# A change to a kernel

A Trainium2 kernel in raw Bass. Each change is traced through the code before it is run; then its result is given, and at the end why.

## The kernel

This version passes the check below. Parts that the changes do not touch are left out, as marked.

~~~python
from contextlib import ExitStack
import concourse.bass as bass
from concourse import mybir
F32 = mybir.dt.float32
I32 = mybir.dt.int32
ALU = mybir.AluOpType
ACT = mybir.ActivationFunctionType
X = mybir.AxisListType.X
P = 128
# ... lines 10 to 19 stand in the diff
    NODES = out.shape[0]
    NPAD = x.shape[0]
    NB = NPAD // P
    NG = NB // GROUP
    C = src_tiles.shape[0]
    NT = C * EIGHT
    HALF = C // 2
# ... lines 27 to 33 stand in the diff
        with eng.Fori(2, PAIRS) as i:
            yield "pair", i
        with eng.Fori(1, NG) as g:
            with eng.Fori(0, LEAD) as i:
                yield "pair", g * PAIRS + i
            yield "a", g - 1
            yield "pair", g * PAIRS + LEAD
# ... lines 41 to 49 stand in the diff
        return not isinstance(k, int) or 0 <= k < C
    table_src = nc.dram_tensor("table_src", [NPAD, 2 * D], F32).ap()
    table_dst = nc.dram_tensor("table_dst", [NPAD + P, 2 * D], F32).ap()
    tables = [None, nc.dram_tensor("table_1", [NPAD, D], F32).ap(), nc.dram_tensor("table_2", [NPAD, D], F32).ap()]
    with ExitStack() as ctx:
        def sb(name, shape, dt=F32):
            return ctx.enter_context(nc.sbuf_tensor(name, shape, dt))
        def sem(name):
            return ctx.enter_context(nc.semaphore(name))
        x_sb = sb("x_sb", [P, NB, D])
        xh = sb("xh", [P, NB, D])
        sums = [sb(f"sums{n}", [P, NPAD + P]) for n in range(2)]
# ... lines 62 to 70 left out
        part_i = sb("part_i", [P, 1], I32)
        part_f = sb("part_f", [P, 1])
        ident_i = sb("ident_i", [P, P], I32)
        ident = sb("ident", [P, P])
        ones = sb("ones", [P, 1])
        w_nodes = sb("w_nodes", [D + 1, 4 * D])
# ... lines 77 to 84 stand in the diff
        msg_one = sb("msg_one", [P, DX])
        total = sb("total", [P, GROUP])
        nmean = sb("nmean", [P, GROUP])
        xc = sb("xc", [P, GROUP, D])
        sq = sb("sq", [P, GROUP, D])
# ... lines 90 to 92 left out
        rroot = sb("rroot", [P, 2 * GROUP])
        staged_T = sb("staged_T", [P, GP])
        new_rows = sb("new_rows", [P, GROUP, D])
# ... lines 96 to 100 left out
        rows = [sb(f"rows{s}", [P, EIGHT, 2 * D]) for s in range(2)]
# ... lines 102 to 104 left out
        dstw = [sb(f"dstw{s}", [WIN, CE], I32) for s in range(2)]
        dtab = [sb(f"dtab{s}", [WIN, 2 * D]) for s in range(2)]
        hot_mem = [sb(f"hotT{s}", [P, CE]) for s in range(2)]
        hotT = [m[0:WIN, :] for m in hot_mem]
# ... lines 109 to 122 stand in the diff
        ps_w = [ctx.enter_context(nc.psum_tensor(f"ps_w{s}", [P, 512], F32)) for s in range(2)]
        ps_t = ctx.enter_context(nc.psum_tensor("ps_t", [P, 8, P], F32))
        x_in = [sem(f"x_in{g}") for g in range(NG)]
        weights_in, index_in = sem("weights_in"), sem("index_in")
        idx_in = [sem(f"idx_in{s}") for s in range(2)]
        edge_in = [sem(f"edge_in{s}") for s in range(2)]
        dtab_in = [sem(f"dtab_in{s}") for s in range(2)]
# ... lines 130 to 136 stand in the diff
        first_node_made = sem("first_node_made")
        late_made, stray_summed, flag_ready = sem("late_made"), sem("stray_summed"), sem("flag_ready")
        p_total, p_nmean, p_xc, p_sq, p_var, p_root_in, p_root, p_rroot = (
            sem(f"p_{n}") for n in "total nmean xc sq var root_in root rroot".split())
        h_made, xh_made, h_turned, hT_made = sem("h_made"), sem("xh_made"), sem("h_turned"), sem("hT_made")
        node_prod, copied_act, copied_dve = sem("node_prod"), sem("copied_act"), sem("copied_dve")
        hotT_made, z_ready, z_added = sem("hotT_made"), sem("z_ready"), sem("z_added")
        absd, expd, logd = sem("absd"), sem("expd"), sem("logd")
        gate_arg, gate_made, plus_made, msg_made = sem("gate_arg"), sem("gate_made"), sem("plus_made"), sem("msg_made")
        equal_made, hot_made, window_done, window_added = sem("equal_made"), sem("hot_made"), sem("window_done"), sem("window_added")
        class Taking:
            def __init__(self, name, per_layer):
                self.per_layer = per_layer
                (self.staged, self.turned, self.rows_turned, self.t_free, self.rows_free, self.rows_made, self.cnt, self.rcnt,
                 self.dpos, self.hnew, self.x1, self.total, self.nmean, self.xc, self.sq, self.var, self.root_in, self.root,
                 self.rroot, self.dinv, self.rd, self.scaled, self.biased) = (sem(f"{name}_{what}") for what in (
                     "staged turned rows_turned t_free rows_free rows_made cnt rcnt dpos hnew x1 total nmean xc sq var "
                     "root_in root rroot dinv rd scaled biased").split())
                self.stored = [sem(f"{name}_stored{n}") for n in range(1, 4)]
# ... lines 156 to 162 stand in the diff
                                                     sem("f_acc"))
        x_v = x.rearrange("(b p) d -> p b d", p=P)
        tsrc_v = table_src.rearrange("(b p) d -> p b d", p=P)
        tdst_v = table_dst[0:NPAD, :].rearrange("(b p) d -> p b d", p=P)
        table_v = [t.rearrange("(b p) d -> p b d", p=P) for t in tables[1:]]
        N_WEIGHTS, N_INDEX = 6, 3
        def along(a, n):
            return a.unsqueeze(2).to_broadcast([a.shape[0], a.shape[1], n])
        def across(a, k):
            return a.unsqueeze(1).to_broadcast([a.shape[0], k, a.shape[1]])
        def blocks(a, g):
            if isinstance(g, int):
                return a[:, g * GROUP:(g + 1) * GROUP, :]
            return a[:, bass.ds(g * GROUP, GROUP), :]
        def columns(a, g):
            return a[:, bass.ds(g * GROUP, GROUP)]
        def sums_of(layer, g, n):
# ... lines 180 to 189 stand in the diff
        block = ctx.enter_context(nc.Block())
        @block.sync
        def _(sp):
            sp.dma_start(blocks(x_sb, 0), blocks(x_v, 0)).then_inc(x_in[0], 16)
            sp.dma_start(w_nodes[:, :], W_nodes).then_inc(weights_in, 16)
            for g in range(1, NG):
                sp.dma_start(blocks(x_sb, g), blocks(x_v, g)).then_inc(x_in[g], 16)
            for to, of in ((w_edge[:, :], W_edge), (w_gcn[1][:, :], W1), (w_gcn[2][:, :], W2),
                           (b_gcn[1][:, :], b1.partition_broadcast(P)), (b_gcn[2][:, :], b2.partition_broadcast(P))):
                sp.dma_start(to, of).then_inc(weights_in, 16)
            for to, of in ((base_b[:, :], chunk_base.partition_broadcast(P)), (dst_i[:, :, :], dst_cols),
                           (ew_sb[:, :, :], ew_cols)):
                sp.dma_start(to, of).then_inc(index_in, 16)
            def load_idx(k, s):
                sp.dma_start(idx[s][:, :], src_tiles[bass.ds(k, 1), :, :].rearrange("a p j -> (a p) j"))\
                    .then_inc(idx_in[s], 16)
            def load_chunk(k, s):
                sp.dma_start(dstw[s][:, :], dst_rows[bass.ds(k, 1), :].rearrange("a e -> (a e)").partition_broadcast(WIN))\
# ... lines 208 to 223 stand in the diff
                if layer < 2:
                    sp.dma_start(blocks(table_v[layer], g), new_rows[:, :, :]).then_inc(F.stored[layer], 16)
                elif is_last(g):
                    n = NODES // P - g * GROUP
                    sp.dma_start(out[g * GP:g * GP + n * P, :].rearrange("(b p) d -> p b d", p=P), new_rows[:, 0:n, :])\
                        .then_inc(F.stored[layer], 16)
                    sp.dma_start(out[g * GP + n * P:NODES, :], new_rows[0:NODES % P, n, :]).then_inc(F.stored[layer], 16)
# ... lines 231 to 233 left out
            def free_rows(layer, g, F):
                sp.wait_ge(F.stored[layer], g * 16 + 16)
                sp.sem_inc(F.rows_free, 1)
            for F in (first_take, retake):
# ... lines 238 to 246 stand in the diff
                    for s in range(2):
# ... lines 248 to 254 stand in the diff
                            load_chunk(k, s)
                with sp.If(any_stray(sp)):
                    with sp.Fori(0, C) as c:
                        with sp.Fori(0, EIGHT) as j:
                            t = c * EIGHT + j
                            sp.wait_ge(f_next, t + (layer * (NT + 1) + 1))
                            sp.dma_start(idx[0][:, 0:1], src_tiles[bass.ds(c, 1), :, bass.ds(j, 1)]
                                         .rearrange("a p j -> (a p) j"), allow_slow_non_contiguous=True).then_inc(f_in, 16)
                            if layer == 0:
                                sp.dma_start(idx[1][:, 0:1], dst_tiles[bass.ds(c, 1), :, bass.ds(j, 1)]
                                             .rearrange("a p j -> (a p) j"), allow_slow_non_contiguous=True).then_inc(f_in, 16)
                                sp.dma_start(edge_sb[0][:, 0:P], edge_T[:, bass.ds(t * P, P)]).then_inc(f_in, 16)
# ... lines 267 to 269 left out
                    sp.wait_ge(retaken, layer + 1)
                store_rows(layer, NG - 1, first_take)
                if layer < 2:
                    free_rows(layer, NG - 1, first_take)
            sp.wait_ge(first_take.stored[2], 16 * (NG + 1))
        @block.gpsimd
# ... lines 276 to 285 stand in the diff
            for g in range(NG):
                pool.wait_ge(h_made, g + 1)
                pool.tensor_tensor(blocks(xh, g), blocks(x_sb, g), new_rows[:, :, :], ALU.add).then_inc(xh_made, 1)
# ... lines 289 to 295 stand in the diff
                    if what != "pair":
                        continue
                    for s in range(2):
                        k = i * 2 + s
                        pool.wait_ge(idx_in[s], i * 16 + 16 * (layer * HALF + 1))
                        if is_at_least(i, 1):
                            if layer == 0:
                                pool.wait_ge(z_added, k * 4 - 4)
                            else:
                                pool.wait_ge(window_done, k + (layer * C - 1))
# ... lines 306 to 309 left out
                with pool.If(any_stray(pool)):
                    with pool.Fori(0, NT) as t:
                        if layer == 0:
                            pool.wait_ge(f_in, t * 48 + 48)
                            pool.sem_inc(gathers_let, 1)
                            gather(rows[0][:, 0, :], table_src, idx[0][:, 0:1]).then_inc(f_rows, 16)
                            gather(rows[1][:, 0, :], table_dst, idx[1][:, 0:1]).then_inc(f_rows, 16)
# ... lines 317 to 320 left out
                    pool.wait_ge(retaken, layer + 1)
                    pool.wait_ge(retake.stored[layer], 16 * (NG - 1))
        @block.scalar
# ... lines 324 to 353 stand in the diff
                act.wait_ge(expd, k + 1)
# ... lines 355 to 361 stand in the diff
                if is_chunk(k - 2):
                    gates(k - 2, s)
            act.preload_act_table_set("natural_log_exp_and_others")
            def stage(layer, g, F):
                n = F.count(layer, g)
                act.wait_ge(F.turned, n)
# ... lines 368 to 374 stand in the diff
                act.wait_ge(F.xc, F.count(0, g))
                act.activation(sq[:, :, :], xc[:, :, :], ACT.Square).then_inc(F.sq, 1)
# ... lines 377 to 379 left out
            def begin_sums(layer, g, F):
                act.wait_ge(F.rows_turned, F.count(layer, g) + 1)
                act.activation(sums_of(layer + 1, g, D), ps_t[0:D, 0:GROUP, :].rearrange("d b n -> d (b n)"), ACT.Copy)\
                    .then_inc(F.t_free, 1)
# ... lines 384 to 401 stand in the diff
                act.sem_inc(F.t_free, 1)
            for what, i in schedule(act):
                if what == "pair":
# ... lines 405 to 410 left out
            with act.If(any_stray(act)):
                with act.Fori(0, NT) as t:
                    act.wait_ge(f_z2, t + 1)
                    act.activation(az[0][:, 0, :, :], z[0][:, 0, :, :], ACT.Abs).then_inc(f_abs, 1)
                    act.wait_ge(f_abs, t + 1)
                    act.activation(az[0][:, 0, :, :], az[0][:, 0, :, :], ACT.Exp, scale=-1.0).then_inc(f_exp, 1)
                    act.wait_ge(f_exp, t + 1)
                    act.activation(az[0][:, 0, :, :], az[0][:, 0, :, :], ACT.Ln, bias=1.0).then_inc(f_log, 1)
# ... lines 419 to 440 stand in the diff
                    if g >= 1:
                        pe.wait_ge(hT_made, g)
                    for j in range(GROUP):
                        last = pe.transpose(ps_t[0:D, j, :], new_rows[:, j, :], ident[:, :])
# ... lines 445 to 465 stand in the diff
            def products(k, s, i):
                pe.wait_ge(edge_in[s], i * 16 + 16)
                pe.wait_ge(dtab_in[s], i * 16 + 16)
                pe.wait_ge(hotT_made, k + 1)
                for q in range(4):
                    if is_at_least(k, 1):
                        pe.wait_ge(z_added, k * 4 + (q - 3))
                    for j in (2 * q, 2 * q + 1):
                        to = ps_z[:, q, (j % 2) * 2 * D:(j % 2 + 1) * 2 * D]
                        pe.matmul(to, edge_sb[s][:, j * P:(j + 1) * P], w_edge[:, :], start=True, stop=False)
                        last = pe.matmul(to, hotT[s][:, j * P:(j + 1) * P], dtab[s][:, :], start=False, stop=True)
                    last.then_inc(z_ready, 1)
            def window(K, s, rows_of, width):
                pe.wait_ge(hot_made, K + 1)
                if is_at_least(K, 2):
                    pe.wait_ge(window_added, K - 1)
                for j in range(EIGHT):
                    last = pe.matmul(ps_w[s][0:width, 0:WIN], rows_of[:, j, :], hot[s][:, j, :],
# ... lines 484 to 494 stand in the diff
                    pe.wait_ge(f_hot, n + (layer * NT * NB + 1))
                    pe.matmul(ps_w[0][0:DX, 0:P], msg_one[:, :], hot_one, start=True, stop=True).then_inc(f_sum, 1)
            def turn_sums(layer, g, F):
# ... lines 498 to 500 left out
                for j in range(GROUP):
                    if layer == 0:
                        last = pe.transpose(ps_t[:, j, 0:DX], staged_T[0:DX, j * P:(j + 1) * P], ident[0:DX, 0:DX])
                    else:
                        last = pe.matmul(ps_t[:, j, 0:D], staged_T[0:D, j * P:(j + 1) * P], w_gcn[layer][:, :],
                                         start=True, stop=True)
                last.then_inc(F.turned, 1)
            def turn_rows(layer, g, F):
                pe.wait_ge(F.rows_made, F.count(layer, g))
                for j in range(GROUP):
                    last = pe.transpose(ps_t[0:D, j, :], new_rows[:, j, :], ident[:, :])
                last.then_inc(F.rows_turned, 1)
# ... lines 513 to 524 stand in the diff
                pe.sem_inc(F.turned, 1)
                pe.sem_inc(F.rows_turned, 1)
            pe.wait_ge(flag_ready, 1)
            for what, i in schedule(pe):
                if what == "pair":
# ... lines 530 to 535 left out
            with pe.If(any_stray(pe)):
                with pe.Fori(0, NT) as t:
                    pe.wait_ge(f_in, t * 48 + 48)
                    pe.matmul(ps_z[:, 0, 0:2 * D], edge_sb[0][:, 0:P], w_edge[:, :], start=True, stop=True)\
# ... lines 540 to 546 stand in the diff
                    if what == "pair":
                        for s in range(2):
                            pe.wait_ge(rows_in[s], i * (16 * EIGHT) + (layer * HALF + 1) * 16 * EIGHT)
                            window(i * 2 + (layer * C + s), s, rows1[s], D)
                    else:
                        take(layer, i, first_take, what)
                with pe.If(any_stray(pe)):
# ... lines 554 to 568 stand in the diff
            dve.memset(msg_one[:, :], 0.0)
            dve.wait_ge(ints_made, 3)
# ... lines 571 to 574 left out
            def p_center(g):
                dve.wait_ge(x_in[g], 16)
                dve.reduce_sum(total[:, :], blocks(x_sb, g), X).then_inc(p_total, 1)
# ... lines 578 to 584 stand in the diff
                dve.reduce_sum(var[:, :], blocks(xh, g), X).then_inc(p_var, 1)
                dve.wait_ge(p_var, g + 1)
                TS(root_in[:, 0:GROUP], var[:, :], 1.0 / D, EPS, ALU.mult, ALU.add).then_inc(p_root_in, 1)
                dve.wait_ge(p_root, g + 1)
                dve.reciprocal(rroot[:, 0:GROUP], root[:, 0:GROUP]).then_inc(p_rroot, 1)
                dve.wait_ge(p_rroot, g + 1)
# ... lines 591 to 604 stand in the diff
            for g in range(NG + 1):
                if g + 1 < NG:
                    p_center(g + 1)
                if g < NG:
# ... lines 609 to 614 stand in the diff
            dve.wait_ge(first_node_made, 2)
            TT(late[:, :, :], dst_i[:, :, :], along(first_node[:, 0:C], EIGHT), ALU.is_lt).then_inc(late_made, 1)
            dve.wait_ge(rel_made, 1)
            TS(stray[:, :, :], dst_rel[:, :, :], float(WIN), None, ALU.is_ge).then_inc(inside_made, 1)
            dve.wait_ge(inside_made, 1)
            dve.scalar_tensor_tensor(out=stray[:, :, :], in0=dst_rel[:, :, :], scalar=0.0, in1=stray[:, :, :],
                                     op0=ALU.is_lt, op1=ALU.add).then_inc(stray_made, 1)
            dve.wait_ge(late_made, 1)
            dve.reduce_sum(strays[:, 1:2], late[:, :, :].rearrange("p c j -> p (c j)"), X).then_inc(stray_counted, 1)
# ... lines 624 to 631 left out
            def add_sources(k, s, i):
                dve.wait_ge(rows_in[s], i * (16 * EIGHT) + 16 * EIGHT)
                if is_at_least(k, 2):
                    dve.wait_ge(plus_made, k - 1)
                for q in range(4):
                    dve.wait_ge(z_ready, k * 4 + (q + 1))
                    TT(z[s][:, 2 * q:2 * q + 2, :, :].rearrange("p a b d -> p (a b d)"), ps_z[:, q, 0:4 * D],
# ... lines 639 to 652 stand in the diff
                rel_k = dst_rel[:, bass.ds(k, 1), :].rearrange("p a j -> p (a j)")
                to = hoti[s] if weighted else hot[s]
                if weighted:
                    dve.wait_ge(hot_made, K - 1)
                made = TT(to[:, :, :], across(iota_f[:, 0:WIN], EIGHT), along(rel_k, WIN), ALU.is_equal)
                if not weighted:
                    made.then_inc(hot_made, 1)
                    return
                made.then_inc(equal_made, 1)
                dve.wait_ge(equal_made, K - C + 1)
                TT(hot[s][:, :, :], hoti[s][:, :, :], along(ew_sb[:, bass.ds(k, 1), :].rearrange("p a j -> p (a j)"), WIN),
                   ALU.mult).then_inc(hot_made, 1)
            def add_window(k, s, K, width, layer=0):
                base = dve.value_load(base_b[0:1, bass.ds(k, 1)], min_val=0, max_val=NPAD - 1)
                at = sums[layer % 2][0:width, bass.ds(base, WIN)]
                dve.wait_ge(window_done, K + 1)
                if is_at_least(K, 1):
                    dve.wait_ge(window_added, K)
                TT(at, at, ps_w[s][0:width, 0:WIN], ALU.add).then_inc(window_added, 1)
# ... lines 672 to 687 stand in the diff
                    with dve.Fori(0, EIGHT) as j:
                        t = c * EIGHT + j
# ... lines 690 to 713 left out
                        else:
                            dve.wait_ge(f_rows, t * 16 + (32 * NT + 16 * (layer - 1) * NT + 16))
                            TS(msg_one[:, 0:D], rows1[0][:, 0, :], stray_t, ew_t, ALU.mult, ALU.mult).then_inc(f_msg, 1)
                        dve.tensor_copy(rel[:, :], dst_t).then_inc(f_rel, 1)
                        with dve.Fori(0, NB) as w:
# ... lines 719 to 723 left out
                            TS(rel[:, :], rel[:, :], float(-P), None, ALU.add).then_inc(f_rel, 1)
                            at_w = sums[layer % 2][0:DX, bass.ds(w * P, P)]
                            dve.wait_ge(f_sum, n + 1)
# ... lines 727 to 732 stand in the diff
                TS(cnt[:, :], ps_t[:, 0:GROUP, D], 1.0, None, ALU.max).then_inc(F.cnt, 1)
                TS(dpos[:, :], ps_t[:, 0:GROUP, D + 1], 1.0, 0.0, ALU.add, ALU.is_gt).then_inc(F.dpos, 1)
                TS(root_in[:, GROUP:], ps_t[:, 0:GROUP, D + 1], 1.0, 1e-30, ALU.add, ALU.max).then_inc(F.root_in, 1)
# ... lines 736 to 738 left out
                TT(sq[:, :, :], ps_t[:, 0:GROUP, 0:D], along(rcnt[:, :], D), ALU.mult).then_inc(F.hnew, 1)
                dve.wait_ge(F.hnew, n)
                TT(blocks(x_sb, g), sq[:, :, :], blocks(xh, g), ALU.add).then_inc(F.x1, 1)
# ... lines 742 to 767 left out
            def rows_gcn(layer, g, F):
# ... lines 769 to 776 left out
                TT(sq[:, :, :], xc[:, :, :], across(b_gcn[layer][:, :], GROUP), ALU.add).then_inc(F.biased, 1)
                dve.wait_ge(F.biased, m)
                if layer == 1:
                    free_to_write(n, F)
                    relu_times(new_rows[:, :, :], sq[:, :, :], columns(dinv, g)).then_inc(F.rows_made, 1)
                else:
                    dve.wait_ge(F.rows_free, n)
# ... lines 784 to 802 stand in the diff
                dve.wait_ge(retake.t_free, v)
# ... lines 804 to 822 stand in the diff
                for what, i in schedule(dve):
                    if what != "pair":
                        take(layer, i, first_take, what)
                        continue
                    for s in range(2):
                        k = i * 2 + s
                        targets(k, s, k + layer * C, True)
                        if is_chunk(k - 1):
                            add_window(k - 1, 1 - s, k + (layer * C - 1), D, layer)
                add_window(C - 1, 1, (layer + 1) * C - 1, D, layer)
                dve.wait_ge(window_added, (layer + 1) * C)
# ... lines 834 to 840 stand in the diff
    import concourse.bacc as bacc
    from concourse.bass_utils import run_bass_kernel_spmd as run
    nodes, edges = x.shape[0], src.shape[0]
    node_pad = -nodes % (P * GROUP)
    tile_pad = -edges % (2 * P * EIGHT)
# ... lines 846 to 852 left out
    both = np.concatenate([W_e, W_n], axis=1)
# ... lines 854 to 869 left out
~~~

## The check

Each version is built for the chip and then run in the instruction-level simulator with its race detector on. The run must end, and the outputs must be finite and agree with the reference within bounds. A version can fail by a data race, a semaphore race, a deadlock, NaN or inf, wrong values, a read of memory that it has not written, or a refusal by the build. The simulator fills memory that was never written with NaN and refuses most reads of bytes that still belong to an earlier tile.

## Change 1, to the kernel above

~~~diff
--- before.py
+++ after.py
@@ -10,10 +10,11 @@
 D = 96
 DE = 64
 EPS = 1e-5
-WIN = 96
+WIN = 80
 EIGHT = 8
 GROUP = 7
 LEAD = 3
+BEHIND = 4
 DX = D + 2
 def gnn_program(nc, x, src_tiles, dst_rows, dst_cols, dst_tiles, ew_cols, chunk_base, edge_T,
                 W_nodes, W_edge, W1, b1, W2, b2, out):
@@ -27,7 +28,7 @@
     PAIRS = HALF // NG
     CE = EIGHT * P
     GP = GROUP * P
-    assert NB % GROUP == 0 and C % 2 == 0 and HALF % NG == 0 and PAIRS >= LEAD + 3 and NG >= 2
+    assert NB % GROUP == 0 and C % 2 == 0 and HALF % NG == 0 and PAIRS >= LEAD + 4 and NG >= 2
     def schedule(eng):
         for i in range(2):
             yield "pair", i
@@ -41,9 +42,11 @@
             yield "b", g - 1
             yield "pair", g * PAIRS + (LEAD + 1)
             yield "c", g - 1
-            with eng.Fori(LEAD + 2, PAIRS) as i:
+            yield "pair", g * PAIRS + (LEAD + 2)
+            yield "d", g - 1
+            with eng.Fori(LEAD + 3, PAIRS) as i:
                 yield "pair", g * PAIRS + i
-            yield "d", g - 1
+            yield "e", g - 1
     def is_at_least(k, least):
         return not isinstance(k, int) or k >= least
     def is_chunk(k):
@@ -77,8 +80,8 @@
         w_edge = sb("w_edge", [DE, 2 * D])
         w_gcn = [None, sb("w1_sb", [D, D]), sb("w2_sb", [D, D])]
         b_gcn = [None, sb("b1_sb", [P, D]), sb("b2_sb", [P, D])]
-        first_node = sb("first_node", [P, C + LEAD], I32)
-        late = sb("late", [P, C, EIGHT])
+        AHEAD = 2 * LEAD - BEHIND
+        first_node = sb("first_node", [P, C + AHEAD], I32)
         strays = sb("strays", [P, 2])
         flag = sb("flag", [1, 1], I32)
         rel = sb("rel", [P, 1])
@@ -109,14 +112,14 @@
         hot = [sb(f"hot{s}", [P, EIGHT, WIN]) for s in range(2)]
         hoti = [m[:, 0:EIGHT * WIN].rearrange("p (j w) -> p j w", w=WIN) for m in hot_mem]
         ZW = EIGHT * 2 * D
-        work = sb("work", [P, 4 * ZW])
-        z, az = ([work[:, (2 * n + s) * ZW:(2 * n + s + 1) * ZW].rearrange("p (j h d) -> p j h d", h=2, d=D)
-                  for s in range(2)] for n in range(2))
-        PQ = GROUP * 4 * D
-        pq = [work[:, s * PQ:(s + 1) * PQ].rearrange("p (b n) -> p b n", n=4 * D) for s in range(2)]
-        hT = [rows[s][0:D + 1, :, :].rearrange("p a d -> p (a d)")[:, 0:GP].rearrange("p (b n) -> p b n", n=P)
-              for s in range(2)]
-        xc_all = sums[1][:, 0:NB * D].rearrange("p (b d) -> p b d", d=D)
+        work = sb("work", [P, 6 * ZW])
+        z, az, gp = ([work[:, (2 * n + s) * ZW:(2 * n + s + 1) * ZW].rearrange("p (j h d) -> p j h d", h=2, d=D)
+                      for s in range(2)] for n in range(3))
+        late = gp[1].rearrange("p j h d -> p (j h d)")[:, 0:C * EIGHT].rearrange("p (c j) -> p c j", j=EIGHT)
+        PQ = 4
+        pq = [work[:, s * GROUP * 2 * D:(s + 1) * GROUP * 2 * D].rearrange("p (b n) -> p b n", n=2 * D) for s in range(PQ)]
+        hT = sums[1][0:D + 1, 0:NPAD].rearrange("p (b n) -> p b n", n=P)
+        p_xc_t = [xc, sq]
         msg = [sb(f"msg{s}", [P, EIGHT, DX]) for s in range(2)]
         hot_one = hot[0][:, :, :].rearrange("p j w -> p (j w)")[:, 0:P]
         ps_z = ctx.enter_context(nc.psum_tensor("ps_z", [P, 4, 512], F32))
@@ -130,7 +133,7 @@
         dstw_in = [sem(f"dstw_in{s}") for s in range(2)]
         rows_in = [sem(f"rows_in{s}") for s in range(2)]
         tail_stored = sem("tail_stored")
-        pq_stored = [sem(f"pq{s}_stored") for s in range(2)]
+        pq_stored = [sem(f"pq{s}_stored") for s in range(PQ)]
         gathers_let, sums_let = sem("gathers_let"), sem("sums_let")
         ints_made, consts_made, ident_made, zeros_made = sem("ints_made"), sem("consts_made"), sem("ident_made"), sem("zeros_made")
         rel_made, inside_made, stray_made, stray_counted = sem("rel_made"), sem("inside_made"), sem("stray_made"), sem("stray_counted")
@@ -156,7 +159,7 @@
             def count(self, layer, g):
                 return g + (layer * self.per_layer + 1)
         first_take, retake = Taking("take", NG), Taking("retake", NG - 1)
-        retaken = sem("retaken")
+        strays_added, retaken = sem("strays_added"), sem("retaken")
         f_next, f_in, f_rows, f_z, f_z1, f_z2 = sem("f_next"), sem("f_in"), sem("f_rows"), sem("f_z"), sem("f_z1"), sem("f_z2")
         f_abs, f_exp, f_log, f_arg, f_plus, f_gate = sem("f_abs"), sem("f_exp"), sem("f_log"), sem("f_arg"), sem("f_plus"), sem("f_gate")
         f_prod, f_msg, f_rel, f_hot, f_sum, f_acc = (sem("f_prod"), sem("f_msg"), sem("f_rel"), sem("f_hot"), sem("f_sum"),
@@ -180,10 +183,11 @@
             return sums[layer % 2][0:n, bass.ds(g * GP, GP)]
         def is_last(g):
             return isinstance(g, int) and g == NG - 1
-        def first_tables_stored(eng):
-            eng.wait_ge(tail_stored, 16)
-            for s in range(2):
-                eng.wait_ge(pq_stored[s], 32 * len(range(s, NG, 2)))
+        def tables_stored(eng, n):
+            if n > NG:
+                eng.wait_ge(tail_stored, 16)
+            for s in range(PQ):
+                eng.wait_ge(pq_stored[s], 16 * len(range(s, n, PQ)))
         def any_stray(eng):
             eng.wait_ge(flag_ready, 1)
             return eng.value_load(flag[0:1, 0:1], min_val=0, max_val=2 * NT * P) > 0
@@ -208,16 +212,18 @@
                     .then_inc(dstw_in[s], 16)
                 sp.dma_start(edge_sb[s][:, :], edge_T[:, bass.ds(k * CE, CE)]).then_inc(edge_in[s], 16)
                 if not is_at_least(k, 2):
-                    first_tables_stored(sp)
+                    tables_stored(sp, 2 * NG)
                 base = sp.value_load(base_b[0:1, bass.ds(k, 1)], min_val=0, max_val=NPAD - 1)
                 sp.dma_start(dtab[s][:, :], table_dst[bass.ds(base, WIN), :]).then_inc(dtab_in[s], 16)
-            sp.wait_ge(zeros_made, 3)
+            sp.wait_ge(zeros_made, 2)
             sp.dma_start(table_dst[NPAD:NPAD + P, :], sums[0][:, 0:2 * D]).then_inc(tail_stored, 16)
-            for g in range(NG):
-                sp.wait_ge(copied_act, 4 * (g + 1))
-                sp.wait_ge(copied_dve, 3 * (g + 1))
-                sp.dma_start(blocks(tsrc_v, g), pq[g % 2][:, :, 0:2 * D]).then_inc(pq_stored[g % 2], 16)
-                sp.dma_start(blocks(tdst_v, g), pq[g % 2][:, :, 2 * D:]).then_inc(pq_stored[g % 2], 16)
+            for u in range(2 * NG):
+                sp.wait_ge(copied_act, 2 * (u + 1))
+                sp.wait_ge(copied_dve, 2 * (u + 1))
+                sp.dma_start(blocks(tsrc_v if u < NG else tdst_v, u % NG), pq[u % PQ]).then_inc(pq_stored[u % PQ], 16)
+                if u == NG:
+                    for s in range(2):
+                        load_idx(s, s)
             sp.wait_ge(index_in, 16 * N_INDEX)
             def store_rows(layer, g, F):
                 sp.wait_ge(F.rows_made, F.count(layer, g))
@@ -238,9 +244,9 @@
                 sp.sem_inc(F.rows_free, 1)
             for layer in range(3):
                 for what, i in schedule(sp):
-                    if what == "c":
+                    if what == "d":
                         store_rows(layer, i, first_take)
-                    if what == "d":
+                    if what == "e":
                         free_rows(layer, i, first_take)
                     if what != "pair":
                         continue
@@ -248,7 +254,8 @@
                         k = i * 2 + s
                         if is_at_least(i, 1):
                             sp.wait_ge(rows_in[s], (i + layer * HALF) * (16 * EIGHT))
-                        load_idx(k, s)
+                        if layer or is_at_least(i, 1):
+                            load_idx(k, s)
                         if layer == 0:
                             if is_at_least(i, 1):
                                 sp.wait_ge(z_ready, k * 4 - 4)
@@ -276,10 +283,13 @@
         def _(pool):
             pool.iota(iota_i[:, :], pattern=[[1, P]], base=0, channel_multiplier=0).then_inc(ints_made, 1)
             pool.iota(part_i[:, :], pattern=[[0, 1]], base=0, channel_multiplier=1).then_inc(ints_made, 1)
-            pool.memset(first_node[:, 0:LEAD], 0).then_inc(first_node_made, 1)
-            pool.iota(first_node[:, LEAD:].rearrange("p (g c) -> p g c", g=NG), pattern=[[GP, NG], [0, 2 * PAIRS]],
+            pool.memset(first_node[:, 0:AHEAD], 0).then_inc(first_node_made, 1)
+            pool.iota(first_node[:, AHEAD:].rearrange("p (g c) -> p g c", g=NG), pattern=[[GP, NG], [0, 2 * PAIRS]],
                       base=0, channel_multiplier=0).then_inc(first_node_made, 1)
             pool.iota(ident_i[:, :], pattern=[[1, P]], base=0, channel_multiplier=-1).then_inc(ints_made, 1)
+            pool.memset(hT[:, :, :], 1.0).then_inc(zeros_made, 1)
+            pool.memset(sums[1][:, NPAD:], 0.0)
+            pool.memset(sums[0][:, :], 0.0).then_inc(zeros_made, 1)
             def gather(to, table, index):
                 return pool.indirect_dma_start(out=to, out_offset=None, in_=table,
                                                in_offset=bass.IndirectOffsetOnAxis(ap=index, axis=0))
@@ -289,7 +299,7 @@
             for layer in range(3):
                 table = table_src if layer == 0 else tables[layer]
                 if layer == 0:
-                    first_tables_stored(pool)
+                    tables_stored(pool, NG)
                 else:
                     pool.wait_ge(first_take.stored[layer - 1], 16 * NG)
                 for what, i in schedule(pool):
@@ -324,30 +334,33 @@
         def _(act):
             def p_square(g):
                 act.wait_ge(p_xc, g + 1)
-                act.activation(blocks(xh, g), blocks(xc_all, g), ACT.Square).then_inc(p_sq, 1)
-            def p_step(g):
+                act.activation(blocks(xh, g), p_xc_t[g % 2][:, :, :], ACT.Square).then_inc(p_sq, 1)
+            def p_copy(u):
+                if u >= PQ:
+                    act.wait_ge(pq_stored[u % PQ], 16 * (u // PQ))
+                for q in (2, 3):
+                    n = 2 if q == 2 else 1
+                    act.wait_ge(node_prod, 4 * u + q + 1)
+                    act.activation(pq[u % PQ][:, 2 * q:2 * q + n, :].rearrange("p b n -> p (b n)"), ps_z[:, q, 0:n * 2 * D],
+                                   ACT.Copy).then_inc(copied_act, 1)
+            p_square(0)
+            act.wait_ge(zeros_made, 1)
+            for g in range(NG + 1):
                 if g + 1 < NG:
                     p_square(g + 1)
                 if g < NG:
                     act.wait_ge(p_root_in, g + 1)
                     act.activation(root[:, 0:GROUP], root_in[:, 0:GROUP], ACT.Sqrt).then_inc(p_root, 1)
                     act.wait_ge(h_turned, g + 1)
-                    if g >= 2:
-                        act.wait_ge(node_prod, (g - 1) * GROUP)
-                    act.activation(hT[g % 2][0:D, :, :], ps_t[0:D, 0:GROUP, :], ACT.Copy).then_inc(hT_made, 1)
+                    act.activation(hT[0:D, g * GROUP:(g + 1) * GROUP, :], ps_t[0:D, 0:GROUP, :], ACT.Copy).then_inc(hT_made, 1)
                 if g >= 1:
-                    if g >= 3:
-                        act.wait_ge(pq_stored[(g - 1) % 2], 32 * ((g - 1) // 2))
-                    for j in range(3, GROUP):
-                        act.wait_ge(node_prod, (g - 1) * GROUP + j + 1)
-                        act.activation(pq[(g - 1) % 2][:, j, :], ps_z[:, j % 4, 0:4 * D], ACT.Copy).then_inc(copied_act, 1)
-            p_square(0)
-            for g in range(NG + 1):
-                p_step(g)
+                    p_copy(g - 1)
+            for u in range(NG, 2 * NG):
+                p_copy(u)
             def logs(k, s):
                 act.wait_ge(z_added, k * 4 + 4)
                 if is_at_least(k, 2):
-                    act.wait_ge(msg_made, k * 2 - 2)
+                    act.wait_ge(plus_made, k - 1)
                 act.activation(az[s][:, :, :, :], z[s][:, :, :, :], ACT.Abs).then_inc(absd, 1)
                 act.wait_ge(absd, k + 1)
                 act.activation(az[s][:, :, :, :], az[s][:, :, :, :], ACT.Exp, scale=-1.0).then_inc(expd, 1)
@@ -355,7 +368,7 @@
                 act.activation(az[s][:, :, :, :], az[s][:, :, :, :], ACT.Ln, bias=1.0).then_inc(logd, 1)
             def gates(k, s):
                 act.wait_ge(gate_arg, k + 1)
-                act.activation(az[s][:, :, 0, :], az[s][:, :, 0, :], ACT.Exp).then_inc(gate_made, 1)
+                act.activation(gp[s][:, :, 0, :], gp[s][:, :, 0, :], ACT.Exp).then_inc(gate_made, 1)
             def step(k, s):
                 if is_chunk(k - 1):
                     logs(k - 1, 1 - s)
@@ -368,7 +381,7 @@
                 if F is retake or is_last(g):
                     act.wait_ge(window_added, (layer + 1) * C)
                 else:
-                    act.wait_ge(window_added, g * (2 * PAIRS) + (layer * C + 2 * (PAIRS + LEAD) - 3))
+                    act.wait_ge(window_added, g * (2 * PAIRS) + (layer * C + 2 * (PAIRS + LEAD) - BEHIND))
                 width = D if layer else DX
                 act.activation(staged_T[0:width, :], sums_of(layer, g, width), ACT.Copy).then_inc(F.staged, 1)
             def squares(g, F):
@@ -384,18 +397,19 @@
             def take(layer, g, F, what):
                 if what == "a":
                     stage(layer, g, F)
-                    if layer == 0:
-                        squares(g, F)
                 if what == "b" and layer == 0:
+                    squares(g, F)
+                if what == "c" and layer == 0:
                     roots(g, F)
                     act.preload_act_table_set("natural_log_exp_and_others")
-                if what == "c" and layer < 2:
+                if what == "d" and layer < 2:
                     begin_sums(layer, g, F)
             def retake_all(layer):
                 v = first_take.count(layer, NG - 1)
                 act.wait_ge(first_take.turned, v)
+                act.wait_ge(strays_added, layer + 1)
                 with act.Fori(0, NG - 1) as g:
-                    for what in "abc":
+                    for what in "abcd":
                         take(layer, g, retake, what)
                 act.wait_ge(retaken, layer + 1)
             for F in (first_take, retake):
@@ -419,22 +433,30 @@
                     act.wait_ge(f_arg, t + 1)
                     act.activation(az[0][:, 0, 0, :], az[0][:, 0, 0, :], ACT.Exp).then_inc(f_gate, 1)
                 retake_all(0)
-            for what in "abc":
+            for what in "abcd":
                 take(0, NG - 1, first_take, what)
             for layer in (1, 2):
                 with act.Fori(0, NG - 1) as g:
-                    for what in "abc":
+                    for what in "abcd":
                         take(layer, g, first_take, what)
                 with act.If(any_stray(act)):
                     retake_all(layer)
-                for what in "abc":
+                for what in "abcd":
                     take(layer, NG - 1, first_take, what)
         @block.tensor
         def _(pe):
             pe.wait_ge(consts_made, 3)
             pe.wait_ge(ident_made, 1)
-            pe.wait_ge(zeros_made, 3)
             pe.wait_ge(weights_in, 16 * N_WEIGHTS)
+            def node_products(u):
+                for q in range(4):
+                    if u >= 1:
+                        pe.wait_ge(copied_dve if q < 2 else copied_act, 2 * (u - 1) + q % 2 + 1)
+                    for j in range(2 * q, min(2 * q + 2, GROUP)):
+                        last = pe.matmul(ps_z[:, q, (j % 2) * 2 * D:(j % 2 + 1) * 2 * D], hT[:, u % NG * GROUP + j, :],
+                                         w_nodes[:, u // NG * 2 * D:(u // NG + 1) * 2 * D], start=True, stop=True)
+                    last.then_inc(node_prod, 1)
+            pe.wait_ge(zeros_made, 1)
             for g in range(NG + 1):
                 if g < NG:
                     pe.wait_ge(h_made, g + 1)
@@ -445,21 +467,11 @@
                     last.then_inc(h_turned, 1)
                 if g >= 1:
                     pe.wait_ge(hT_made, g)
-                    for j in range(GROUP):
-                        m = (g - 1) * GROUP + j
-                        if j in (4, 5, 6):
-                            before = m - 4
-                        else:
-                            before = (g - 2) * GROUP + (j + 4 if j < 3 else 3)
-                        if before >= 0:
-                            if before % GROUP < 3:
-                                pe.wait_ge(copied_dve, before // GROUP * 3 + before % GROUP + 1)
-                            else:
-                                pe.wait_ge(copied_act, before // GROUP * 4 + before % GROUP - 2)
-                        pe.matmul(ps_z[:, j % 4, 0:4 * D], hT[(g - 1) % 2][:, j, :], w_nodes[:, :], start=True, stop=True)\
-                            .then_inc(node_prod, 1)
+                    node_products(g - 1)
+            for u in range(NG, 2 * NG):
+                node_products(u)
             pe.wait_ge(copied_act, 4 * NG)
-            pe.wait_ge(copied_dve, 3 * NG)
+            pe.wait_ge(copied_dve, 4 * NG)
             pe.wait_ge(stray_counted, 2)
             pe.matmul(ps_w[0][0:1, 0:1], ones[:, :], strays[:, 0:1], start=True, stop=False)
             pe.matmul(ps_w[0][0:1, 0:1], ones[:, :], strays[:, 1:2], start=False, stop=True).then_inc(stray_summed, 1)
@@ -484,11 +496,11 @@
                                      start=(j == 0), stop=(j == EIGHT - 1))
                 last.then_inc(window_done, 1)
             def first_layer_step(k, s, i):
+                if is_chunk(k):
+                    products(k, s, i)
                 if is_chunk(k - 3):
                     pe.wait_ge(msg_made, k * 2 - 4)
                     window(k - 3, 1 - s, msg[1 - s], DX)
-                if is_chunk(k):
-                    products(k, s, i)
             def stray_windows(layer, t):
                 with pe.Fori(0, NB) as w:
                     n = t * NB + w
@@ -513,12 +525,12 @@
             def take(layer, g, F, what):
                 if what == "a":
                     turn_sums(layer, g, F)
-                if what == "c" and layer < 2:
+                if what == "d" and layer < 2:
                     turn_rows(layer, g, F)
             def retake_all(layer):
                 pe.wait_ge(first_take.t_free, first_take.count(layer, NG - 1))
                 with pe.Fori(0, NG - 1) as g:
-                    for what in "abc":
+                    for what in "abcd":
                         take(layer, g, retake, what)
                 pe.wait_ge(retaken, layer + 1)
             for F in (first_take, retake):
@@ -540,7 +552,7 @@
                         .then_inc(f_z, 1)
                     stray_windows(0, t)
                 retake_all(0)
-            for what in "abc":
+            for what in "abcd":
                 take(0, NG - 1, first_take, what)
             for layer in (1, 2):
                 for what, i in schedule(pe):
@@ -554,15 +566,11 @@
                     with pe.Fori(0, NT) as t:
                         stray_windows(layer, t)
                     retake_all(layer)
-                for what in "abc":
+                for what in "abcd":
                     take(layer, NG - 1, first_take, what)
         @block.vector
         def _(dve):
             TT, TS = dve.tensor_tensor, dve.tensor_scalar
-            for s in range(2):
-                dve.memset(rows[s][D:D + 1, :, :], 1.0).then_inc(zeros_made, 1)
-            dve.memset(sums[0][:, :], 0.0).then_inc(zeros_made, 1)
-            dve.memset(sums[1][:, NPAD:], 0.0)
             dve.memset(ones[:, :], 1.0).then_inc(consts_made, 1)
             for s in range(2):
                 dve.memset(msg[s][:, :, D:D + 1], 1.0)
@@ -578,7 +586,7 @@
                 dve.wait_ge(p_total, g + 1)
                 TS(nmean[:, :], total[:, :], -1.0 / D, None, ALU.mult).then_inc(p_nmean, 1)
                 dve.wait_ge(p_nmean, g + 1)
-                TT(blocks(xc_all, g), blocks(x_sb, g), along(nmean[:, :], D), ALU.add).then_inc(p_xc, 1)
+                TT(p_xc_t[g % 2][:, :, :], blocks(x_sb, g), along(nmean[:, :], D), ALU.add).then_inc(p_xc, 1)
                 dve.wait_ge(p_xc, g + 1)
             def p_rows(g):
                 dve.wait_ge(p_sq, g + 1)
@@ -591,14 +599,15 @@
                 if g >= 1:
                     dve.wait_ge(h_turned, g)
                     dve.wait_ge(xh_made, g)
-                relu_times(new_rows[:, :, :], blocks(xc_all, g), rroot[:, 0:GROUP]).then_inc(h_made, 1)
+                relu_times(new_rows[:, :, :], p_xc_t[g % 2][:, :, :], rroot[:, 0:GROUP]).then_inc(h_made, 1)
                 dve.wait_ge(h_made, g + 1)
-            def p_copy(g):
-                if g >= 2:
-                    dve.wait_ge(pq_stored[g % 2], 32 * (g // 2))
-                for j in range(3):
-                    dve.wait_ge(node_prod, g * GROUP + j + 1)
-                    dve.tensor_copy(pq[g % 2][:, j, :], ps_z[:, j % 4, 0:4 * D]).then_inc(copied_dve, 1)
+            def p_copy(u):
+                if u >= PQ:
+                    dve.wait_ge(pq_stored[u % PQ], 16 * (u // PQ))
+                for q in range(2):
+                    dve.wait_ge(node_prod, 4 * u + q + 1)
+                    dve.tensor_copy(pq[u % PQ][:, 2 * q:2 * q + 2, :].rearrange("p b n -> p (b n)"), ps_z[:, q, 0:4 * D])\
+                        .then_inc(copied_dve, 1)
             def relu_times(out, a, scale):
                 return dve.scalar_tensor_tensor(out=out, in0=a, scalar=0.0, in1=along(scale, D), op0=ALU.max, op1=ALU.mult)
             p_center(0)
@@ -609,6 +618,8 @@
                     p_rows(g)
                 if g >= 1:
                     p_copy(g - 1)
+            for u in range(NG, 2 * NG):
+                p_copy(u)
             dve.wait_ge(index_in, 16 * N_INDEX)
             TS(window_node[:, :], base_b[:, :], part_f[:, :], None, ALU.add)
             TT(dst_rel[:, :, :], dst_i[:, :, :], along(base_b[:, :], EIGHT), ALU.subtract).then_inc(rel_made, 1)
@@ -639,14 +650,18 @@
                        rows[s][:, 2 * q:2 * q + 2, :].rearrange("p a d -> p (a d)"), ALU.add).then_inc(z_added, 1)
             def sum_args(k, s):
                 dve.wait_ge(logd, k + 1)
-                dve.scalar_tensor_tensor(out=az[s][:, :, 0, :], in0=z[s][:, :, 0, :], scalar=0.0, in1=az[s][:, :, 0, :],
+                if is_at_least(k, 2):
+                    dve.wait_ge(msg_made, k * 2 - 2)
+                dve.scalar_tensor_tensor(out=gp[s][:, :, 0, :], in0=z[s][:, :, 0, :], scalar=0.0, in1=az[s][:, :, 0, :],
                                          op0=ALU.min, op1=ALU.subtract).then_inc(gate_arg, 1)
-                dve.scalar_tensor_tensor(out=az[s][:, :, 1, :], in0=z[s][:, :, 1, :], scalar=0.0, in1=az[s][:, :, 1, :],
+                dve.scalar_tensor_tensor(out=gp[s][:, :, 1, :], in0=z[s][:, :, 1, :], scalar=0.0, in1=az[s][:, :, 1, :],
                                          op0=ALU.max, op1=ALU.add).then_inc(plus_made, 1)
             def messages(k, s):
                 dve.wait_ge(gate_made, k + 1)
                 dve.wait_ge(plus_made, k + 1)
-                TT(msg[s][:, :, 0:D], az[s][:, :, 0, :], az[s][:, :, 1, :], ALU.mult).then_inc(msg_made, 1)
+                if is_at_least(k, 2):
+                    dve.wait_ge(window_done, k - 1)
+                TT(msg[s][:, :, 0:D], gp[s][:, :, 0, :], gp[s][:, :, 1, :], ALU.mult).then_inc(msg_made, 1)
                 dve.tensor_copy(msg[s][:, :, D + 1:DX].rearrange("p j a -> p (j a)"),
                                 ew_sb[:, bass.ds(k, 1), :].rearrange("p a j -> p (a j)")).then_inc(msg_made, 1)
             def targets(k, s, K, weighted):
@@ -672,16 +687,15 @@
             def first_layer_step(k, s, i):
                 if is_chunk(k):
                     targets_hot(k, s, i)
-                if is_chunk(k - 3):
-                    messages(k - 3, 1 - s)
                 if is_chunk(k - 1):
                     add_sources(k - 1, 1 - s, i if s else i - 1)
                 if is_chunk(k - 2):
                     sum_args(k - 2, s)
+                if is_chunk(k - 4):
+                    add_window(k - 4, s, k - 4, DX)
                 if is_chunk(k - 3):
-                    add_window(k - 3, 1 - s, k - 3, DX)
-                if is_chunk(k - 1):
-                    targets(k - 1, 1 - s, k - 1, False)
+                    targets(k - 3, 1 - s, k - 3, False)
+                    messages(k - 3, 1 - s)
             def strays_of(layer):
                 dve.drain().then_inc(f_next, 1)
                 with dve.Fori(0, C) as c:
@@ -727,6 +741,7 @@
                             TT(at_w, at_w, ps_w[0][0:DX, 0:P], ALU.add).then_inc(f_acc, 1)
                             dve.wait_ge(f_acc, n + 1)
                         dve.drain().then_inc(f_next, 1)
+                dve.drain().then_inc(strays_added, 1)
             def center(g, F):
                 n = F.count(0, g)
                 dve.wait_ge(F.turned, n + 1)
@@ -784,19 +799,19 @@
                     dve.scalar_tensor_tensor(out=new_rows[:, :, :], in0=sq[:, :, :], scalar=0.0, in1=blocks(x_sb, g),
                                              op0=ALU.max, op1=ALU.add).then_inc(F.rows_made, 1)
             def take(layer, g, F, what):
-                if what == "a":
+                if what == "b":
                     if layer == 0:
                         center(g, F)
                     else:
                         rows_gcn(layer, g, F)
-                if what == "b" and layer == 0:
+                if what == "c" and layer == 0:
                     rows_first(g, F)
             def retake_all(layer):
                 v = first_take.count(layer, NG - 1)
                 dve.wait_ge(first_take.rows_free, v)
                 dve.wait_ge(first_take.t_free, v)
                 with dve.Fori(0, NG - 1) as g:
-                    for what in "ab":
+                    for what in "abc":
                         take(layer, g, retake, what)
                 v = retake.count(layer, NG - 1)
                 dve.wait_ge(retake.rows_free, v)
@@ -804,19 +819,20 @@
                 dve.drain().then_inc(retaken, 1)
             dve.wait_ge(xh_made, NG)
             dve.wait_ge(h_turned, NG)
+            tables_stored(dve, 2 * NG)
             for what, i in schedule(dve):
                 if what == "pair":
                     for s in range(2):
                         first_layer_step(i * 2 + s, s, i)
                 else:
                     take(0, i, first_take, what)
-            for k in range(C, C + 3):
+            for k in range(C, C + 4):
                 first_layer_step(k, k % 2, k // 2)
             dve.wait_ge(window_added, C)
             with dve.If(any_stray(dve)):
                 strays_of(0)
                 retake_all(0)
-            for what in "ab":
+            for what in "abc":
                 take(0, NG - 1, first_take, what)
             for layer in (1, 2):
                 dve.wait_ge(first_take.t_free, layer * NG + 1)
@@ -834,7 +850,7 @@
                 with dve.If(any_stray(dve)):
                     strays_of(layer)
                     retake_all(layer)
-                take(layer, NG - 1, first_take, "a")
+                take(layer, NG - 1, first_take, "b")
 def kernel(x, src, dst, edge_attr_64, edge_weight, L0_gnn_W_e, L0_gnn_b_e, L0_gnn_W_n, L0_gnn_b_n,
            L1_gnn_W1, L1_gnn_b1, L1_gnn_W2, L1_gnn_b2):
     import numpy as np
~~~

### Trace

1. Hunks in diff order.
- Constants: WIN 96 to 80, `BEHIND = 4`, PAIRS >= LEAD + 4.
- `schedule`: takes become a to e, one pair between a, b, c and d.
- `first_node` is offset by AHEAD; `late` moves into `gp[1]`.
- `work` grows to 6·ZW with `gp`; `pq` becomes four slots; `hT` moves to `sums[1]`; `p_xc_t` is `xc`/`sq`.
- Semaphores: four `pq_stored`, new `strays_added`, `tables_stored`.
- SP: stores per unit u, early `load_idx`.
- Pool: memsets of `sums`.
- ACT: `p_copy(u)`, `logs`, `gates` on `gp`, `stage` count.
- PE: `node_products`, products before window.
- DVE: `p_copy`, `sum_args`, `messages`, reordered steps, takes at b and c.

2. Extents in `work`. ZW is 8·192 = 1536 floats: z is 0..3071, az 3072..6143, gp 6144..9215. Four `pq` slots of 7·192 = 1344 end at 5376. `late` starts at 7680, so it misses every `pq` slot. It needs C·8 <= 1536, hence C <= 192; C is not printed. `late` is written and summed by DVE before the first `sum_args` overwrites gp[1] on DVE. Growth is 12 KiB, less 1 KiB from `hot` and the old `late`. The node count is not printed, so no total can be formed.

3. Does every `hT` byte have a writer? Pool executes `memset(hT, 1.0)` on partitions 0..96, then increments `zeros_made`. ACT waits for 1 and copies rows 0..95 per block; PE also waits for 1 and for `hT_made` g. Row 96 holds ones, and `w_nodes` has 97 rows. The next writer of `sums[1]` is `begin_sums`, behind PE's later `rows_turned`. After the node products, rows 96 and above of `sums[1]` matter only in the stray branch, whose `at_w` takes 0:DX; without strays layer 1 uses width D.

4. The zero fill of `sums[0]` and of the `sums[1]` tail moved to Pool. SP waits `zeros_made` 2 for the tail store. DVE adds windows after `tail_stored` through `tables_stored(dve, 2 * NG)` and after `xh_made` NG, a later Pool increment. The first adds are ordered.

5. Node products. For u=0, q 0..2 carry two matmuls of 192 columns and q 3 one; 384 floats fit a bank. Two `start=True` in one bank: the Trainium skill (PSUM) says the second clears bits and not data, and nothing accumulates here, so both results stand. `node_prod` reaches 4u+q+1, as both copies wait. For u=1 PE waits `copied_dve` 1, 2 and `copied_act` 1, 2 for the four banks. At the end both counts are 2·2NG = 4NG, matching the printed waits.

6. `pq` reuse. Unit 4 takes slot 0 after `pq_stored[0]` 16; unit 8 after 32. Copies for a slot's next use wait for the prior DMA, so no two DMAs share a semaphore in flight. Pool waits for only the first NG units: these are the `table_src` stores, all it gathers from in layer 0's ordinary path. SP waits for 2NG before reading `table_dst`.

7. `p_xc_t`. `p_center(g+1)` overwrites the slot of g-1. `p_rows(g-1)` earlier waited `p_sq` g, so ACT's read is over, and `h_made` g closes DVE's own read.

8. The step pipeline at k. DVE runs targets_hot(k), add_sources(k-1), sum_args(k-2), add_window(k-4), targets(k-3), messages(k-3). PE at k runs products(k), then window(k-3) with `msg_made` 2k-4, exactly the messages up to k-3. add_window(k-4) needs `window_done` k-3, from PE step k-1. products(k) needs `z_added` up to 4k, from DVE's add_sources(k-1), which needs only PE step k-1. No cycle appears. First trips: k=3 does messages(0) and window(0), k=4 add_window(0). The symbolic loop begins at i=2, k=4, so k-4 >= 0.

9. Does `targets(k-3)` overwrite `hot` while window(k-5) reads it? It has no wait in the unweighted case. The preceding `add_window(k - 4, ...)` waited `window_done` k-3, which covers k-5. For `msg`, `dve.wait_ge(window_done, k - 1)` with its own k covers window k-2. For `gp`, `msg_made` k·2-2 covers the earlier product. For `az`, `logs` waits `plus_made` k-1, after both reads of the same slot.

10. Tail: DVE runs k = C..C+3; at C+3, s is 1 and C-1 is odd, so `ps_w[1]` is right. PE needs C+2 and ACT C+1; their tail loops are left out and need no more than before.

11. Stage. After "pair" gP+2, k is 2gP+5, and DVE has added 2gP+2 windows. ACT at a for g-1 waits (g-1)·2P + 2P + 6 - 4 = 2gP+2. It is met.

12. DVE no longer takes at a, so add_window(2gP+2) may run while ACT copies group g-1's columns. Do they overlap? `first_node` with AHEAD 2 gives chunk 2gP+2 the node g·GP, so a chunk reaching below is counted in `late`. Layers 1 and 2 of the passing kernel already overlapped such adds with the stage (DVE had added 2gP+5 there, ACT awaited 2gP+3). Safety rests on sorted targets with bases past the boundary, now one chunk earlier. The host lines are left out; this remains data-dependent, as does WIN = 80 creating strays.

13. Takes: center and squares meet at b, rows_first and roots at c, turn_rows, begin_sums and store at d, free at e. Within each, the producer's call precedes any further pair on the consumer. The last take uses "abc" and "b" on DVE, "abcd" elsewhere. `strays_added` is raised and awaited only inside the stray branch.

14. Early `load_idx(s, s)` replaces the layer 0, i = 0 loads that the new condition skips; `idx_in` counts stay 16 each.

15. Forecast: nothing certain fails. The riskiest new access is the window addition beside the stage copy, held off by the 2gP+2 count with the matching AHEAD, given sorted targets. Remaining doubts are the unseen SBUF total and the input's strays. A pass is expected.

Verdict before the run: it passes the check (chance of passing: 79 in 100).

### Result

The version passed the check.

## Why change 1 passed

A near version failed with a data race:

~~~text
RaceCondition: Serialization hazard (Pool instruction with Q7 core 6 writing SBUF partitions 96-111 then Pool instruction with Q7 core 0 writing SBUF partitions 96-111): the earlier instruction is Pool instruction #11 and engine Pool is only synchronized with Pool instructions through #4 when the current instruction issues; two Q7 cores both reading, or both writing, the same 16 SBUF partitions at the same time can corrupt data and hang the Pool engine (seen on trn2 hardware). Make the Pool engine wait for the earlier instruction's completion before it issues the current one.
Earlier instruction:
[cut]
~~~

From that version to this one:

~~~diff
--- before.py
+++ after.py
@@ -288,6 +288,6 @@
                       base=0, channel_multiplier=0).then_inc(first_node_made, 1)
             pool.iota(ident_i[:, :], pattern=[[1, P]], base=0, channel_multiplier=-1).then_inc(ints_made, 1)
+            pool.memset(hT[:, :, :], 1.0).then_inc(zeros_made, 1)
             pool.memset(sums[1][:, NPAD:], 0.0)
-            pool.memset(hT[D:D + 1, :, :], 1.0).then_inc(zeros_made, 1)
             pool.memset(sums[0][:, :], 0.0).then_inc(zeros_made, 1)
             def gather(to, table, index):
@@ -345,4 +345,5 @@
                                    ACT.Copy).then_inc(copied_act, 1)
             p_square(0)
+            act.wait_ge(zeros_made, 1)
             for g in range(NG + 1):
                 if g + 1 < NG:
~~~

The easiest place to break was the Pool memset run that this change adds. A Pool compute instruction counts its Q7 cores from its operand's start partition, and two cores writing the same 16 partitions at once is a hazard on trn2 (settled fact and message; the Trainium skill's GPSIMD page adds that consecutive Pool instructions are no barrier between cores).

The near version wrote `pool.memset(hT[D:D + 1, :, :], 1.0)`, which starts at partition 96, so core 0 wrote in 96-111. The message does not name the source lines. Likely the earlier instruction was `pool.memset(sums[1][:, NPAD:], 0.0)`, which starts at 0, so its core 6 owns 96-111. No wait stood between them.

Here `pool.memset(hT[:, :, :], 1.0)` starts at partition 0, like the other printed Pool compute operands. Partitions 96-111 therefore belong to core 6 each time, and one core takes its shares in turn.

The price is that the fill now also covers rows 0 to 95, which ACT writes through `hT[0:D, ...]`. The added `act.wait_ge(zeros_made, 1)` orders those copies after the fill, whose increment is the first on that semaphore. By the printed code the order would hold without that wait too (not run): PE waits for `zeros_made` 1 before the transposes that raise `h_turned`, and ACT waits for `h_turned` before each copy.

The trace in hindsight. The forecast was right, but the trace never asked which Q7 cores the new Pool memsets use, the risk that broke the near version. Step 3 closed the other half: the fill of `hT` precedes ACT's copies because "ACT waits for 1". Step 15 put the chief risk at the window addition beside the stage copy instead.

Step 8 is false in "which needs only PE step k-1": `add_sources` also waits on `rows_in[s]` and, from its own k = 2, on `plus_made`. Its finding of no cycle stands.

Steps 10 and 12 rested on what is not printed: the tail loops and the order of the targets. Step 2 formed no total; the pass settles that the space fits, and that the window count gave no detected fault on the tested input. It does not show that the stray branch would pass.

To carry over. When memsets are moved to Pool, compare the start partitions of neighbouring Pool operands, since cores are counted from there and unwaited instructions can meet on one 16-partition group. If a fill is widened to align them, check that every engine writing the newly covered rows is ordered after it, by its own wait or through another engine's.
